# A change to a kernel

A Trainium2 kernel in raw Bass. Each change is traced through the code before it is run; then its result is given, and at the end why.

## The inputs

From the reference program:

~~~python
kernel_name = 'mk_gnn_ffn_d1_gnn_r8_6fe119'
~~~

The reference program's inputs, by name, type and shape:

~~~text
x: float32 [6250, 256]
src: int32 [200000]
dst: int32 [200000]
edge_attr_2: float32 [200000, 2]
L0_gnn_W_forward: float32 [64, 256]
L0_gnn_W_reverse: float32 [64, 256]
L0_gnn_attn_forward: float32 [1, 4, 64]
L0_ffn_gate_w: float32 [256, 16]
L0_ffn_gate_b: float32 [16]
L0_ffn_w1: float32 [16, 256, 512]
L0_ffn_b1: float32 [16, 512]
L0_ffn_w2: float32 [16, 512, 256]
L0_ffn_b2: float32 [16, 256]
L0_ffn_gamma: float32 [256]
L0_ffn_beta: float32 [256]
~~~

## The kernel

This version passes the check below. Parts that the changes do not touch are left out, as marked.

~~~python
from contextlib import ExitStack
import concourse.bass as bass
from concourse import mybir
F32 = mybir.dt.float32
BF16 = mybir.dt.bfloat16
I32 = mybir.dt.int32
U32 = mybir.dt.uint32
ALU = mybir.AluOpType
ACT = mybir.ActivationFunctionType
AX = mybir.AxisListType
ds = bass.ds
P = 128
# ... lines 13 to 16 left out
NT = -(-N // P)
# ... lines 18 to 22 left out
PARTS = [0, 3] + list(range(6, NT, 6)) + [NT]
NPART = len(PARTS) - 1
assert all(p % TRIPLE == 0 for p in PARTS[:-1])
MOST = max(b - a for a, b in zip(PARTS, PARTS[1:]))
assert NG * U == NT and NG % 2 == 1
EDGES = 200000
K = 8
CHUNK = K * P
RING = 4
EARLY = 3
NCH = -(-EDGES // (CHUNK * RING)) * RING
NIT = NCH // RING
# ... lines 35 to 40 left out
HOT = 3
NF = HOT * (NIT - 1)
# ... lines 43 to 47 left out
LEAD = 2
EXTRA = 8192
assert HOT <= EARLY < RING and NF % 3 == 0 and HALF <= NT - 2 * GP and KU * HEADS * W <= 512
MAXWIN = NP // W
MSG = HD + 1
COLS = HD + HEADS
ROW = 2 * COLS
# ... lines 55 to 63 left out
NJ = (2 * N + E * (P - 1)) // P + 1
# ... lines 65 to 73 left out
def after(eng, sem, count):
    if isinstance(count, int) and count <= 0:
        return
    eng.wait_ge(sem, count)
def settle(eng, turns):
    eng.sem_inc(turns, 1)
# ... lines 80 to 84 left out
def groups(eng, step):
    step(0)
    with eng.Fori(1, NG - 1) as i:
        step(i)
    step(NG - 1)
def alternate(eng, step):
    step(0, 0, 0)
    step(1, 1, 0)
    with eng.Fori(1, NG // 2) as k:
# ... lines 94 to 96 left out
def unrolled(eng, step):
    for i in range(NG):
        step(i, i % 2, i // 2)
def build(nc, x, src, src_hot, src_hot_t, dst, attr, w_fwd, w_rev, w_fwd_t, w_rev_t, attn_t, gate_w, gate_b,
          w1, b1, w2, b2, gamma, beta, out):
    table = nc.dram_tensor("node_table", (NP, ROW), F32).ap()
    keys = nc.dram_tensor("hot_keys", (HOT + NF, P), F32).ap()
    dispatched = nc.dram_tensor("dispatched", (SLOTS, XROW), F32).ap()
# ... lines 105 to 158 left out
def stage_edges(nc, tensors, g):
    block = g["block"]
    x, src, dst, attr, table, dispatched = (g[n] for n in ("x", "src", "dst", "attr", "table", "dispatched"))
    ident, ones, eps, iota_w, token_rows, acc, run_max, neg_shift = (
        g[n] for n in ("ident", "ones", "eps", "iota_w", "token_rows", "acc", "run_max", "neg_shift"))
    with ExitStack() as edges:
        esb, _, esem = tensors(edges)
        attr_all = esb("attr_all", [P, 2, NCH * K])
# ... lines 167 to 169 left out
        before = esb("before", [1, NCH], I32)
        behind = esb("behind", [P, NU])
        third = esb("third", [P, 3, NF])
        key = esb("key", [P, HOT, P])
        group_first = esb("group_first", [P, GP])
        key_ready = esem("keys_loaded")
        early_rows = esem("early_rows_gathered")
        s_x, hot_rows, keys = (g[n] for n in ("s_x", "hot_rows", "keys"))
        over_x = token_rows[:, :, :].rearrange("p t d -> p (t d)").bitcast(BF16)
        parts = over_x[:, 0:NT * 3 * ROW].rearrange("p (t m r) -> p t m r", t=NT, m=3)
        onehot = over_x[:, NT * 3 * ROW:NT * 3 * ROW + 2 * GP * P].rearrange("p (v g e) -> p v g e", v=2, g=GP)
        assert NT * 3 * ROW + 2 * GP * P <= 2 * NT * D and 3 * ROW * 2 <= D * 4
        index = esb("index", [P, RING, K], I32)
        rows = esb("rows", [P, RING, K, ROW])
        index_ready = [esem(f"index_ready{s}") for s in range(RING)]
        gathered = [esem(f"gathered{s}") for s in range(RING)]
        prepared = esem("edges_prepared")
        def gather(pool, s, ks, done):
            for k in ks:
                pool.indirect_dma_start(out=rows[:, s, k, :], out_offset=None, in_=table,
                                        in_offset=bass.IndirectOffsetOnAxis(ap=index[:, s, k:k + 1], axis=0))\
                    .then_inc(done, 16)
        with ExitStack() as ctx:
            sb, ps, sem = tensors(ctx)
            dst_i = dst_rel[:, :].bitcast(I32)
            attn_sb = sb("attn_sb", [HD, HEADS])
            w_all = sb("w_all", [P, KC, ROW])
            stats = sb("stats", [P, 2, MOST, 6])
            mv = sb("mv", [P, 3, MOST, 2])
            rstd = sb("rstd", [P, 4, MOST])
            lohi = sb("lohi", [P, 2, NU])
            x_tr = lohi[:, :, :].rearrange("p m n -> p (m n)")[:, 0:3 * 2 * D]\
                .rearrange("p (v w c n) -> p v w c n", v=3, w=2, c=KC)
            tab = rows[:, 0:EARLY, :, :].rearrange("p s k r -> p (s k r)")[:, 0:4 * MOST * ROW]\
                .rearrange("p (v u r) -> p v u r", v=4, u=MOST)
            spare = attr_all[:, :, :].rearrange("p d c -> p (d c)")
# ... lines 206 to 212 stand in the diff
            lohi_c = sb("lohi_c", [P, 2, 7])
            row = [lohi[0:1, 0, :], lohi[0:1, 1, :], behind[0:1, :]]
            chunk = rows[:, EARLY:RING, :, :].rearrange("p s k r -> p (s k r)")[0:1, 0:5 * NCH]\
                .rearrange("p (m c) -> p m c", m=5)
            span = before
            small = sb("small", [1, 16])
            p_xt = ps("p_xt", [P, 3, 512])
            p_tab = ps("p_tab", [P, 3, 512])
            p_a = ps("p_a", [P, 512])
            p_b = ps("p_b", [P, 512])
            p_c = p_xt[:, 2, :]
            p_d = p_tab[:, 2, :]
            s_edge = sem("destinations_and_edge_weights_loaded")
            s_w = sem("weights_loaded")
            s_ident = sem("ident_ready")
            s_chain = sem("dve_steps")
            s_eps = sem("eps_ready")
            s_bn = sem("stats_ready")
            s_mv = sem("mean_var_ready")
            s_sd = sem("deviation_ready")
            s_rstd = sem("rstd_ready")
            s_xt = sem("x_transposed")
            s_xtc = sem("x_t_copied")
            s_tab = sem("table_tile_done")
            s_tabc = [sem("table_tiles_copied_act"), sem("table_tiles_copied_dve")]
            s_max = sem("table_max_taken")
            s_stored = [sem(f"table_stored{v}") for v in range(4)]
            s_part = sem("table_parts_act")
            s_wp = sem("weight_steps_pe")
            s_wd = sem("weight_steps_dve")
            s_mp = sem("ranges_and_maxima_moved")
            s_lohi = sem("range_steps")
            s_ten = sem("maxima_columns")
            s_tenc = sem("maxima_reduced")
            s_shift = sem("shift_value")
            s_init = sem("pool_steps")
            s_hot = sem("one_hot_sources_moved")
            part_of = [max(i for i in range(NPART) if PARTS[i] <= t) for t in range(NT)]
            pairs = -(-NT // 2)
            triples = -(-NT // TRIPLE)
            def pair(q):
                return range(2 * q, min(2 * q + 2, NT))
            def triple(j):
                return range(TRIPLE * j, min(TRIPLE * j + TRIPLE, NT))
            def by_act(j):
                return j % 3 == 2
            def copied(n):
# ... lines 260 to 266 stand in the diff
                    act_steps += 1
                    high_at[i] = act_steps
# ... lines 269 to 282 stand in the diff
            @block.sync
            def _(sp):
                def load(i):
                    sp.dma_start(token_rows[:, PARTS[i]:PARTS[i + 1], 0:D], rows_of(x, i)).then_inc(s_x[i % 4], 16)
                for d, (nat, tr) in enumerate(((g["w_fwd"], g["w_fwd_t"]), (g["w_rev"], g["w_rev_t"]))):
                    sp.dma_start(w_nat[:, d, :], nat).then_inc(s_w, 16)
                    sp.dma_start(w_all[:, :, d * COLS:d * COLS + HD],
                                 tr.rearrange("(c p) f -> p c f", p=P)).then_inc(s_w, 16)
                sp.dma_start(attn_sb[:, :], g["attn_t"]).then_inc(s_w, 16)
                for i in range(NPART):
                    after(sp, s_x[i % 4], 16 * (i // 4))
                    load(i)
                    if i == 1:
                        sp.dma_start(hot_key[0:NF // 3, :, :].bitcast(I32),
                                     g["src_hot"].rearrange("(a b) p -> a b p", b=3)).then_inc(s_hot, 16)
                        sp.dma_start(third[:, 0, :].bitcast(I32), g["src_hot_t"]).then_inc(s_hot, 16)
                sp.dma_start(dst_i[:, :], dst).then_inc(s_edge, 16)
                for s in range(RING):
                    sp.dma_start(index[:, s, :], src[s]).then_inc(index_ready[s], 16)
                for i in range(NPART):
                    for copies, n in copied_part(i):
# ... lines 304 to 315 stand in the diff
                pool.wait_ge(s_init, 1)
                pool.affine_select(out=ident[:, :], in_=ident[:, :], compare_op=ALU.not_equal, fill=1.0,
                                   base=0, pattern=[[-1, P]], channel_multiplier=1).then_inc(s_ident, 1)
                pool.memset(ones[:, :], 1.0).then_inc(s_ident, 1)
                pool.iota(iota_w[:, :], pattern=[[1, W]], base=0, channel_multiplier=0,
                          allow_small_or_imprecise_dtypes=True).then_inc(s_ident, 1)
                pool.iota(group_first[:, :], pattern=[[P, GP]], base=0, channel_multiplier=1,
                          allow_small_or_imprecise_dtypes=True).then_inc(s_ident, 1)
                pool.memset(acc[:, 1:HEADS, :], 0.0).then_inc(s_init, 1)
                pool.wait_ge(s_hot, 32)
                source = hot_key[0:NF // 3, :, :]
                late = [hot_late[0:NF // 3, m, :, :] for m in range(2)]
                pool.tensor_copy(source, source.bitcast(I32)).then_inc(s_init, 1)
                pool.tensor_copy(third[:, 0, :], third[:, 0, :].bitcast(I32)).then_inc(s_init, 1)
                pool.wait_ge(s_init, 4)
                for m in range(2):
                    pool.tensor_scalar(late[m], source, float((m + 1) * GP * P), float(GP * P), ALU.is_ge, ALU.mult)\
                        .then_inc(s_init, 1)
                for m in range(2):
                    pool.tensor_scalar(third[:, m + 1, :], third[:, 0, :], float((m + 1) * GP * P), None, ALU.is_ge)\
                        .then_inc(s_init, 1)
                pool.wait_ge(s_init, 8)
                pool.tensor_tensor(source, source, late[0], ALU.subtract).then_inc(s_init, 1)
                pool.tensor_scalar(third[:, 0, :], third[:, 1, :], -1.0, 1.0, ALU.mult, ALU.add).then_inc(s_init, 1)
                pool.wait_ge(s_init, 10)
                pool.tensor_tensor(source, source, late[1], ALU.subtract).then_inc(s_init, 1)
                pool.tensor_tensor(third[:, 1, :], third[:, 1, :], third[:, 2, :], ALU.subtract).then_inc(s_init, 1)
                def part_of_parts(i, m):
# ... lines 344 to 365 stand in the diff
                    gather(pool, s, [KG], early_rows)
                for s in range(EARLY):
                    pool.wait_ge(index_ready[s], 16)
                    gather(pool, s, range(KG if s < HOT else K), gathered[s])
            @block.scalar
            def _(act):
                def copy(q):
                    n = len(pair(q))
                    act.wait_ge(s_xt, q + 1)
                    if q >= 3:
                        act.wait_ge(s_tab, (2 * q - 5) // TRIPLE + 1)
                    act.activation(x_tr[:, q % 3, 0:n, :, :].rearrange("p w c n -> p (w c n)"),
                                   p_xt[:, q % 3, 0:n * D], ACT.Copy).then_inc(s_xtc, 1)
                def table_copy(j):
                    i = part_of[TRIPLE * j]
                    act.wait_ge(s_tab, j + 1)
# ... lines 382 to 389 stand in the diff
                        last = act.activation(tab[:, i % 4, u, :], p_tab[:, j % 3, m * ROW:(m + 1) * ROW], ACT.Copy,
                                              scale=rstd[:, i % 4, u:u + 1])
                    last.then_inc(s_tabc[0], 1)
                def deviation(i):
                    n = PARTS[i + 1] - PARTS[i]
                    act.wait_ge(s_mv, i + 1)
                    if i >= 4:
                        for copies, m in copied_part(i - 4):
                            act.wait_ge(copies, m)
                    act.activation(rstd[:, i % 4, 0:n], mv[:, i % 3, 0:n, 1], ACT.Sqrt, bias=eps[:, 0:1])\
                       .then_inc(s_sd, 1)
                def high(i):
                    for copies, n in copied_part(i):
                        act.wait_ge(copies, n)
# ... lines 404 to 412 stand in the diff
                for q in range(pairs):
                    copy(q)
                    if q < 2:
                        deviation(q)
                        deviated = q + 1
                    while given < triples and -(-(TRIPLE * given + 1) // 2) + 2 <= q:
                        table_copy(given)
                        given += 3
                    if q >= 2 and deviated < NPART and 2 * q >= PARTS[deviated - 1]:
                        deviation(deviated)
                        deviated += 1
                    if kept < NPART and 2 * q >= PARTS[kept + 1] + 6:
                        high(kept)
                        if kept >= 2:
                            middle(kept - 2)
                        kept += 1
                while deviated < NPART:
                    deviation(deviated)
                    deviated += 1
                while given < triples:
                    table_copy(given)
                    given += 3
                for i in range(kept, NPART + 2):
                    if i < NPART:
                        high(i)
                    if i >= 2:
                        middle(i - 2)
            @block.tensor
            def _(pe):
                pe.wait_ge(s_ident, 1)
# ... lines 443 to 449 left out
                last.then_inc(s_wp, 1)
# ... lines 451 to 459 left out
                def product(t):
# ... lines 461 to 467 left out
                    for c in range(KC):
                        last = pe.matmul(p_tab[:, j % 3, m * ROW:(m + 1) * ROW], x_tr[:, q % 3, t % 2, c, :],
# ... lines 470 to 475 left out
                for c in range(KC):
                    last = pe.matmul(p_b[:, 0:ROW], ones[:, :], w_all[:, c, :], start=(c == 0), stop=(c == KC - 1))
                last.then_inc(s_wp, 1)
# ... lines 479 to 515 left out
            def _(dve):
# ... lines 517 to 525 left out
                dve.wait_ge(s_wp, 1)
                for d in range(2):
                    last = dve.tensor_copy(w_all[:, :, d * COLS + HD:(d + 1) * COLS],
                                           p_a[:, 2 * d * HEADS:2 * (d + 1) * HEADS]
                                           .rearrange("p (c h) -> p c h", c=KC))
                last.then_inc(s_wd, 1)
                link(dve.memset(stats[:, :, :, :], 0.0))
                dve.wait_ge(s_wp, 2)
                dve.scalar_tensor_tensor(out=w_all[:, :, :], in0=p_b[:, 0:ROW].unsqueeze(1)
                                         .broadcast_to([P, KC, ROW]), scalar=-1.0 / D, in1=w_all[:, :, :],
                                         op0=ALU.mult, op1=ALU.add).then_inc(s_wd, 1)
                by_unit = dst_rel[:, :].rearrange("p (c k) -> p c k", k=KU)
                def statistics(i, first, last):
                    dve.wait_ge(s_x[i % 4], 16 * (i // 4 + 1))
                    if first == 0:
                        after(dve, s_mv, i - 1)
                    for u in range(first, last):
                        dve.bn_stats(stats[:, i % 2, u, :], token_rows[:, PARTS[i] + u, :]).then_inc(s_bn, 1)
                def aggregate(i):
                    n = PARTS[i + 1] - PARTS[i]
                    dve.wait_ge(s_bn, PARTS[i + 1])
                    after(dve, s_sd, i - 2)
                    for u in range(n):
                        last = dve.bn_aggr(mv[:, i % 3, u, :], stats[:, i % 2, u, :])
                    last.then_inc(s_mv, 1)
                def inverse(i):
                    n = PARTS[i + 1] - PARTS[i]
                    dve.wait_ge(s_sd, i + 1)
                    dve.reciprocal(rstd[:, i % 4, 0:n], rstd[:, i % 4, 0:n]).then_inc(s_rstd, 1)
                def table_copy(j):
                    i, n = part_of[TRIPLE * j], len(triple(j))
                    u = TRIPLE * j - PARTS[i]
                    dve.wait_ge(s_tab, j + 1)
# ... lines 559 to 566 stand in the diff
                       .then_inc(s_tabc[1], 1)
                def largest(i):
# ... lines 569 to 579 stand in the diff
                    statistics(i, 0, PARTS[i + 1] - PARTS[i])
                    aggregate(i)
                inverse(0)
                for i in range(NPART):
                    mine = [j for j in range(PARTS[i] // TRIPLE, -(-PARTS[i + 1] // TRIPLE)) if not by_act(j)]
                    coming = PARTS[i + 3] - PARTS[i + 2] if i + 2 < NPART else 0
                    half = coming // 2
                    if coming:
                        statistics(i + 2, 0, half)
                    if mine:
                        table_copy(mine[0])
                    if i + 1 < NPART:
                        inverse(i + 1)
                    if coming:
                        statistics(i + 2, half, coming)
                        aggregate(i + 2)
                    for j in mine[1:]:
# ... lines 597 to 603 stand in the diff
                dve.wait_ge(s_edge, 16)
                link(dve.tensor_copy(dst_rel[:, :], dst_i[:, :]))
                dve.tensor_reduce(lohi[:, 0, :], by_unit, AX.X, ALU.min).then_inc(s_lohi, 1)
                dve.tensor_reduce(lohi[:, 1, :], by_unit, AX.X, ALU.max).then_inc(s_lohi, 1)
                dve.wait_ge(s_edge, 32)
                for d in range(2):
                    dve.tensor_reduce(ten[:, 8 + d:9 + d], attr_all[:, d, :], AX.X, ALU.max,
                                      apply_absolute_value=True).then_inc(s_ten, 1)
                dve.wait_ge(s_mp, 1)
                for m, (of, op) in enumerate(((p_xt, ALU.min), (p_tab, ALU.max))):
                    dve.tensor_reduce(lohi_c[0:UB, m, :], of[0:UB, :, :].rearrange("p a (b q) -> p (a b) q", q=P)
                                      [:, 0:7, :], AX.X, op).then_inc(s_lohi, 1)
                dve.wait_ge(s_mp, 2)
                dve.tensor_reduce(ten_max[:, :], p_d[0:10, 0:P], AX.X, ALU.max).then_inc(s_tenc, 1)
                dve.wait_ge(s_mp, 3)
                for m, of in enumerate((p_xt, p_tab)):
                    dve.tensor_copy(row[m][:, 0:4 * UB], of[0:1, 0, 0:4 * UB])
                    dve.tensor_copy(row[m][:, 4 * UB:NU], of[0:1, 1, 0:3 * UB]).then_inc(s_lohi, 1)
                dve.wait_ge(s_lohi, 6)
                by_chunk = [row[m].rearrange("p (c u) -> p c u", u=UPC) for m in range(3)]
                base, most, widest, count, until = (chunk[:, m, :] for m in range(5))
                dve.tensor_copy(firsts[:, :], row[0])
                dve.tensor_reduce(base, by_chunk[0], AX.X, ALU.min)
                link(dve.tensor_reduce(most, by_chunk[1], AX.X, ALU.max))
                link(dve.tensor_tensor(by_chunk[2], by_chunk[0], base.unsqueeze(2).broadcast_to([1, NCH, UPC]),
                                       ALU.subtract))
                dve.sem_inc(s_lohi, 1)
                link(dve.tensor_tensor(row[1], row[1], row[0], ALU.subtract))
                link(dve.tensor_reduce(widest, by_chunk[1], AX.X, ALU.max))
                link(dve.tensor_scalar(widest, widest, float(W), None, ALU.is_ge))
                link(dve.tensor_tensor(most, most, base, ALU.subtract))
# ... lines 635 to 641 left out
                link(dve.tensor_tensor(until, until, count, ALU.subtract))
# ... lines 643 to 647 left out
                for h, (lo_b, behind_b) in enumerate(((p_a, p_c), (p_b, p_tab[:, 1, :]))):
                    half = slice(h * (NU // 2), (h + 1) * (NU // 2))
                    dve.tensor_tensor(by_unit[:, half, :], by_unit[:, half, :],
                                      lo_b[:, 0:NU // 2].unsqueeze(2).broadcast_to([P, NU // 2, KU]),
                                      ALU.subtract)
# ... lines 653 to 662 left out
                dve.wait_ge(s_init, 2)
                dve.tensor_copy(neg_shift[:, :], p_d[:, 2 * P:2 * P + 1]).then_inc(prepared, 1)
        with ExitStack() as ctx:
# ... lines 666 to 710 left out
            def chunks(eng, begin, step, begun=0):
# ... lines 712 to 714 left out
                with eng.Fori(1, NIT - 1) as it:
# ... lines 716 to 723 left out
            def arrived(c, s, it):
                return 16 * (K * it + (K_LAST if final(c) else K) if s >= HOT else KG * (it + 1))
            def all_rows(eng, c, s, it):
                eng.wait_ge(gathered[s], arrived(c, s, it))
                if s < HOT and isinstance(it, int) and it == 0:
                    eng.wait_ge(early_rows, 16 * HOT)
                elif s < HOT:
                    eng.wait_ge(hot_kept, 2 * (fill_of(s, it) + 1))
            def fill_of(s, it):
                return (it - 1) * HOT + s
            def coming(s, it, ahead):
                t, jt = (s + ahead) % RING, it + (s + ahead) // RING
                if t >= HOT or isinstance(jt, int) and not 0 < jt < NIT:
                    return None
                return fill_of(t, jt), t, jt
            def last_in_place(f, s):
                return f - (1, 3, 2)[s]
            def load(eng, ap, most):
                return nc.values_load_multi_w_load_instructions(
                    ap, engines=[eng.engine], min_val=0, max_val=most)[1]
# ... lines 744 to 752 left out
            def _(sp):
                def step(c, s, it, _):
                    after(sp, gathered[s], 16 * (K if s >= HOT else KG) * it)
                    if s < HOT:
                        sp.wait_ge(early_rows, 16 * HOT)
                    sp.dma_start(index[:, s, :], src[c] if isinstance(c, int)
                                 else src[ds(c, 1)].rearrange("a p k -> (a p) k")).then_inc(index_ready[s], 16)
                    if s == 1:
                        sp.wait_ge(hot_built, 2 * HOT * it)
                        sp.dma_start(key[:, :, :], keys[ds(it * HOT, HOT), :].partition_broadcast(P))\
# ... lines 763 to 765 left out
            def _(pool):
                def step(c, s, it, _):
# ... lines 768 to 771 left out
                    gather(pool, s, range(KG if s < HOT else K_LAST if final(c) else K), gathered[s])
                pool.wait_ge(prepared, 1)
                chunks(pool, lambda it: None, step, EARLY)
            @block.scalar
            def _(act):
                def step(c, s, it, _):
                    v = s % 2
                    after(act, rows_used, c)
                    act.activation(attr_p, attr_all[:, :, ds(c * K, K)], ACT.Copy)\
                       .then_inc(attr_ready, 1)
                    all_rows(act, c, s, it)
                    after(act, msg_ready, c - 1)
                    for k in range(K):
                        last = act.activation(p_part[:, v, k, :], rows[:, s, k, COLS:COLS + HD], ACT.Copy,
                                              scale=attr_all[:, 1, ds(c * K + k, 1)])
                    last.then_inc(rev_part, 1)
                    act.wait_ge(score_ready, c + 1)
                    after(act, val_ready, c)
                    act.activation(ex_p, score[:, v, :, :], ACT.Exp, bias=neg_shift[:, 0:1])\
                       .then_inc(exp_ready, 1)
                    if coming(s, it, 1):
                        keep_first(c + 1, *coming(s, it, 1))
                def keep_first(c, f, s, it):
                    act.wait_ge(hot_rows, f + 1)
                    after(act, rows_used, c - RING + 1)
                    act.activation(rows[:, s, KG, :], p_hot[:, s % 2, 0:ROW], ACT.Copy, scale=third[:, 0, ds(f, 1)])\
                       .then_inc(hot_third, 1)
                act.wait_ge(prepared, 1)
                act.wait_ge(s_init, 12)
                chunks(act, lambda it: None, step)
            @block.tensor
            def _(pe):
# ... lines 804 to 809 stand in the diff
                    sum_units(pe, p_win[:, :], hot_ex[:, :, :, :], UPC).then_inc(summed, 1)
                    with pe.If(loaded[s] > EXTRA - 1):
                        ahead, = load(pe, before[:, ds(c, 1)], NCH * (MAXWIN + 1))
                        with pe.Fori(0, loaded[s] >> 13) as j:
# ... lines 814 to 821 stand in the diff
                    for gr in ORDER:
                        if gr in (0, ORDER[HALF]):
                            pe.wait_ge(hot_built, 2 * (HOT + f) + 1 + (gr > 0))
                        width = len(range(gr, NT, GP))
                        for m in range(3):
                            last = pe.matmul(p_hot[:, s % 2, 0:width * ROW], onehot[:, s % 2, gr, :],
                                             parts[:, gr:NT:GP, m, :], start=(gr == 0 and m == 0),
                                             stop=(gr == ORDER[-1] and m == 2))
                    last.then_inc(hot_rows, 1)
                pe.wait_ge(s_init, parts_done)
                chunks(pe, begin, step)
            @block.vector
            def _(dve):
                def begin(it):
                    return load(dve, extras[:, ds(it * RING, RING)], EXTRA * (MAXWIN + 2))
                def first_of(word):
                    return nc.s_assert_within(word & (EXTRA - 1), 0, NP - 1)
                def add_window(psum, node):
                    to = acc[:, :, ds(node, W)]
# ... lines 841 to 846 stand in the diff
                    dve.tensor_tensor(part[:, :, :], rows[:, s, :, 0:COLS],
                                      attr_p[:, 0, :].unsqueeze(2).broadcast_to([P, K, COLS]), ALU.mult)\
                       .then_inc(fwd_part, 1)
                    dve.tensor_tensor(rev_p, rows[:, s, :, COLS + HD:ROW],
                                      attr_p[:, 1, :].unsqueeze(2).broadcast_to([P, K, HEADS]), ALU.mult)\
                       .then_inc(rows_used, 1)
                    if isinstance(c, int) and c == 0:
                        dve.wait_ge(s_iota, 1)
                    after(dve, val_ready, c)
                    dve.tensor_tensor(hot[:, :, :],
                                      dst_rel[:, ds(c * K, K)].unsqueeze(2).broadcast_to([P, K, W]),
                                      iota_p.unsqueeze(1).broadcast_to([P, K, W]), ALU.is_equal)\
                       .then_inc(hot_ready, 1)
                    dve.wait_ge(fwd_part, c + 1)
                    dve.wait_ge(rows_used, c + 1)
                    dve.tensor_tensor(raw[:, :, :], part[:, :, HD:COLS], rev_p, ALU.add).then_inc(raw_ready, 1)
                    dve.wait_ge(raw_ready, c + 1)
                    dve.scalar_tensor_tensor(out=score[:, v, :, :], in0=raw[:, :, :], scalar=0.2, in1=raw[:, :, :],
                                             op0=ALU.mult, op1=ALU.max).then_inc(score_ready, 1)
                    if not isinstance(c, int) or c > 0:
                        finish(c - 1, (s - 1) % RING)
                    dve.wait_ge(score_ready, c + 1)
                    after(dve, max_taken, c)
                    real = K_LAST if final(c) else K
                    dve.tensor_tensor(run_max[:, 0:real, :], run_max[:, 0:real, :], score[:, v, 0:real, :], ALU.max)\
                       .then_inc(max_taken, 1)
                    dve.wait_ge(rev_part, c + 1)
                    after(dve, summed, c)
                    dve.tensor_tensor(msg[:, :, 0:HD], part[:, :, 0:HD], p_part[:, v, :, :], ALU.add)\
                       .then_inc(msg_ready, 1)
                    dve.wait_ge(hot_ready, c + 1)
                    dve.wait_ge(exp_ready, c + 1)
                    dve.tensor_tensor(
                        hot_ex[:, :, :, :],
                        hot[:, :, :].unsqueeze(2).broadcast_to([P, K, HEADS, W]),
# ... lines 882 to 889 stand in the diff
                    dve.wait_ge(key_ready, 16 * it)
                    if not (isinstance(it, int) and it == 1 and s < 2):
                        dve.wait_ge(hot_rows, last_in_place(f, s) + 1)
                    for a, b in ((0, HALF), (HALF, GP)):
                        dve.tensor_tensor(onehot[:, s % 2, a:b, :],
                                          key[:, s, :].unsqueeze(1).broadcast_to([P, b - a, P]),
                                          group_p[:, a:b].unsqueeze(2).broadcast_to([P, b - a, P]), ALU.is_equal)\
                           .then_inc(hot_built, 1)
                def keep_others(f, s, it):
                    dve.wait_ge(hot_third, f + 1)
                    row = rows[:, s, KG, :]
                    for m in range(1, 3):
                        after(dve, hot_kept, 2 * f + m - 1)
                        dve.scalar_tensor_tensor(out=row, in0=p_hot[:, s % 2, m * ROW:(m + 1) * ROW],
                                                 scalar=third[:, m, ds(f, 1)], in1=row, op0=ALU.mult, op1=ALU.add)\
                           .then_inc(hot_kept, 1)
                def finish(c, s):
                    words = load(dve, firsts[:, ds(c * UPC, UPC)], NP - 1)
                    dve.wait_ge(summed, c + 1)
                    for u in range(UPC):
                        after(dve, added, c * UPC + u)
                        add_window(p_win[0:MSG, u * HEADS * W:(u + 1) * HEADS * W], words[u])\
                            .then_inc(added, 1)
                def extra_windows(c, s, word):
                    with dve.If(word > EXTRA - 1):
                        ahead, = load(dve, before[:, ds(c, 1)], NCH * (MAXWIN + 1))
                        here = dst_rel[:, ds(c * K, K)]
                        dve.tensor_scalar(rel_x[:, :], here, float(W), FAR, ALU.is_lt, ALU.mult)
                        dve.tensor_copy(iota_x[:, :], iota_w[:, :])
                        dve.drain()
# ... lines 920 to 943 left out
                dve.sem_inc(hot_built, 2 * HOT)
# ... lines 945 to 948 left out
                dve.wait_ge(s_init, 12)
                chunks(dve, begin, step)
                finish(NCH - 1, RING - 1)
def stage_nodes(nc, tensors, g):
# ... lines 953 to 963 left out
    with ExitStack() as ctx:
# ... lines 965 to 994 left out
        spare = sb("spare", [P, E * NT + (2 + E) * NJ])
        many = spare[:, 0:E * NT].rearrange("p (e t) -> p e t", e=E)
        start, row_f = (spare[:, E * NT + m * NJ:E * NT + (m + 1) * NJ] for m in range(2))
        ntile = sb("ntile", [P, E])
        ends = sb("ends", [P, E])
        cmp = spare[:, E * NT + 2 * NJ:E * NT + (2 + E) * NJ].rearrange("p (j e) -> p j e", e=E)
# ... lines 1001 to 1048 left out
        def reloaded(i):
            return g["s_x"][(NPART + i) % 4], 16 * ((NPART + i) // 4 + 1)
        @block.sync
        def _(sp):
            sp.dma_start(gate_w_sb[:, :, :], g["gate_w"].rearrange("(c p) e -> p c e", p=P)).then_inc(s_in, 16)
            sp.dma_start(gate_b_sb[:, :], g["gate_b"].partition_broadcast(P)).then_inc(s_in, 16)
            sp.wait_ge(g["hot_rows"], NF)
# ... lines 1056 to 1105 left out
        def _(act):
            act.wait_ge(s_top, 1)
            act.activation(eps4[:, :], top4[:, :], ACT.Exp, bias=neg_shift[0:HEADS, 0:1]).then_inc(s_eps, 1)
            def stage(i, a, b):
                for u in range(a, b):
                    t = i * U + u
                    after(act, s_gt, t - reuse(u, GB, U) + 1)
                    act.activation(staged[:, u % GB, :, :], acc[:, :, ds(t * P, P)], ACT.Copy).then_inc(s_st, 1)
            def totals(i):
                act.wait_ge(s_pre, i + 1)
                after(act, s_slot, STEPS * i)
                act.activation(total[:, :, 1:1 + G], p_n[:, 1, 0:E * G].rearrange("p (e g) -> p e g", g=G),
                               ACT.Copy).then_inc(s_tot, 1)
            def transposed(i):
                for u in range(U):
# ... lines 1121 to 1123 left out
                    act.activation(xt[:, u % 2, :, :],
                                   p_t[:, u % 2, 0:D].rearrange("p (c n) -> p c n", c=KC), ACT.Copy)\
# ... lines 1126 to 1220 left out
        def _(dve):
# ... lines 1222 to 1284 left out
            def best_two(i, v, k):
# ... lines 1286 to 1315 left out
                dve.tensor_tensor(xn[:, v, :, D + 2], best[:, :, 1], best[:, :, 0], ALU.subtract)
# ... lines 1317 to 1355 left out
            link(dve.tensor_tensor(region[:, :], total[:, :, 0], region[:, :], ALU.subtract))
# ... lines 1357 to 1366 left out
            link(dve.tensor_tensor(start[:, :], iota_j[:, :], start[:, :], ALU.subtract))
# ... lines 1368 to 1380 left out
def stage_experts(nc, tensors, g):
# ... lines 1382 to 1387 left out
    with ExitStack() as ctx:
# ... lines 1389 to 1426 left out
        def turns_of(eng, step):
            more, = nc.values_load_multi_w_load_instructions(more_turns[:, :], engines=[eng.engine],
# ... lines 1429 to 1431 left out
            with eng.Fori(1, more + 1) as i:
# ... lines 1433 to 1440 left out
        def load(eng, of, i, first, n, most=E - 1):
            return nc.values_load_multi_w_load_instructions(
                of[:, ds(i * R5 + first, n)], engines=[eng.engine], min_val=0, max_val=most)[1]
# ... lines 1444 to 1513 left out
        def _(act):
            def rows_t(j, u):
                act.wait_ge(s_t, j + 1)
                after(act, s_h, j - 1)
                act.activation(xt[:, u, :, :], p_x[:, u, 0:D].rearrange("p (c n) -> p c n", c=KC), ACT.Copy)\
# ... lines 1519 to 1539 left out
            def own_row(j, r):
                act.wait_ge(s_first, j + 1)
                after(act, s_ys, j - 1)
                act.activation(own[:, r % 2, :], xs[:, r, 0:D], ACT.Copy, scale=is_first[:, r:r + 1])\
# ... lines 1544 to 1593 left out
        def _(dve):
# ... lines 1595 to 1601 left out
            def front(j, r, i, e):
# ... lines 1603 to 1614 left out
                dve.scalar_tensor_tensor(out=change[:, r:r + 1], in0=odds[:, r:r + 1], scalar=1.0,
                                         in1=second[:, r:r + 1], op0=ALU.subtract, op1=ALU.mult)\
# ... lines 1617 to 1631 left out
            def step(j, r, i, last):
                if behind(r, last, 1):
                    e, = load(dve, expert_of_tile, i, r, 1)
                else:
                    e, coming = load(dve, expert_of_tile, i, r, 2)
                    front(j + 1, (r + 1) % R5, i + (r + 1) // R5, coming)
# ... lines 1638 to 1642 left out
    with ExitStack() as ctx:
# ... lines 1644 to 1713 left out
        def _(act):
            def second_rows(n):
                act.wait_ge(s_y0[n % LOADED], loaded(n))
                for m, t in enumerate(tiles[n][on_pool[n]:]):
                    z = first_sum[n] + m
                    after(act, s_zd, z - SUMS + 1)
                    act.activation(p_y1[:, z % SUMS, 0:D], y1[:, n % LOADED, t - spots[n], :], ACT.Copy)\
# ... lines 1721 to 1816 left out
def kernel(**inputs):
# ... lines 1818 to 1824 left out
    attr = np.pad(a["edge_attr_2"], ((0, pad), (0, 0)), mode="edge").reshape(NCH, K, P, 2).transpose(2, 3, 0, 1)
    arrays = {
        "x": np.pad(a["x"], ((0, NP - N), (0, 0))),
        "src": src,
        "src_hot": src.reshape(NIT, RING, P, K)[1:, 0:HOT, :, K - 1].reshape(NF, P),
        "src_hot_t": src.reshape(NIT, RING, P, K)[1:, 0:HOT, :, K - 1].reshape(NF, P).T,
        "dst": dst.reshape(P, NCH * K),
        "attr": attr.reshape(P, 2, NCH * K),
# ... lines 1833 to 1857 left out
~~~

## The check

Each version is built for the chip and then run in the instruction-level simulator with its race detector on. The run must end, and the outputs must be finite and agree with the reference within bounds. A version can fail by a data race, a semaphore race, a deadlock, NaN or inf, wrong values, a read of memory that it has not written, or a refusal by the build. The simulator fills memory that was never written with NaN and refuses most reads of bytes that still belong to an earlier tile. The race detector takes semaphore waits and drains, with what follows from them, as order. Queue order serves between TensorE's matmuls and transposes, except in the row-tile case below; on another engine it does not order a compute instruction's write after an earlier compute instruction's read, whatever the distance. It also counts as data races, when nothing orders them, two engines on one PSUM bank and 32-partition quadrant, reads included; two matmuls from different row tiles of one tiling mode into one bank and quadrant; and two Pool instructions in which different Q7 cores both read or both write the same 16 partitions, the cores being counted from each operand's start partition. A wait on an engine's compute instruction covers its earlier compute instructions. Most reads of SBUF or PSUM bytes last written under another tensor's name are refused, padding included.

## Change 1, to the kernel above

~~~diff
--- before.py
+++ after.py
@@ -206,7 +206,6 @@
             hot_key = spare[:, 0:3 * P].rearrange("p (b e) -> p b e", b=3)
             hot_late = spare[:, 3 * P:9 * P].rearrange("p (m b e) -> p m b e", m=2, b=3)
             w_nat = spare[0:HD, 9 * P:9 * P + 2 * D].rearrange("p (d n) -> p d n", d=2)
-            rest = spare[:, 9 * P:9 * P + 2 * MOST * ROW].rearrange("p (v u r) -> p v u r", v=2, u=MOST)
             tab_max = sb("tab_max", [P, 2, HEADS])
             ten = sb("ten", [P, 10])
             ten_max = sb("ten_max", [10, 1])
@@ -260,7 +259,17 @@
                 return (s_tabc[0], n // 3), (s_tabc[1], n - n // 3)
             def copied_part(i):
                 return copied(-(-PARTS[i + 1] // TRIPLE))
-            high_at, mid_at, rest_at, low_at = {}, {}, {}, {}
+            high_at, mid_at, low_at = {}, {}, {}
+            score_at, largest_at, rest_at, max_steps = {}, {}, {}, 0
+            for i in range(NPART + 1):
+                if i:
+                    score_at[i - 1], largest_at[i - 1] = max_steps + 1, max_steps + 2
+                    max_steps += 2
+                if i >= 2:
+                    max_steps += 1
+                    rest_at[i - 2] = max_steps
+            max_steps += 1
+            rest_at[NPART - 1] = max_steps
             act_steps, pool_steps = 0, 12
             for i in range(NPART + 2):
                 if i < NPART:
@@ -269,14 +278,18 @@
                 if i >= 2:
                     act_steps += 1
                     mid_at[i - 2] = act_steps
-            for i in range(NPART + 1):
-                if i < NPART:
-                    pool_steps += 1
-                    rest_at[i] = pool_steps
-                if i >= 1:
-                    pool_steps += 1
-                    low_at[i - 1] = pool_steps
+            for i in range(NPART):
+                pool_steps += 1
+                low_at[i] = pool_steps
             parts_done = pool_steps
+            def rest_of(i):
+                return tab[:, i % 4, 0:PARTS[i + 1] - PARTS[i], :]
+            def take_high(eng, i):
+                eng.wait_ge(s_stored[i % 4], 16 * (i // 4 + 1))
+                eng.wait_ge(s_part, high_at[i])
+                eng.wait_ge(s_max, largest_at[i])
+                eng.tensor_tensor(rest_of(i), rest_of(i), parts[:, PARTS[i]:PARTS[i + 1], 0, :], ALU.subtract)\
+                   .then_inc(s_max, 1)
             def rows_of(dram, i):
                 a, b = PARTS[i], PARTS[i + 1]
                 return dram[a * P:b * P, :].rearrange("(u p) d -> p u d", p=P)
@@ -304,12 +317,15 @@
                         sp.wait_ge(copies, n)
                     sp.dma_start(rows_of(table, i), tab[:, i % 4, 0:PARTS[i + 1] - PARTS[i], :])\
                       .then_inc(s_stored[i % 4], 16)
-                sp.wait_ge(s_init, 12)
-                sp.dma_start(keys[HOT:HOT + NF, :].rearrange("(a b) p -> a b p", b=3), hot_key[0:NF // 3, :, :]).then_inc(s_hot, 16)
-                sp.wait_ge(s_hot, 48)
-                sp.wait_ge(s_init, parts_done)
-                sp.wait_ge(s_edge, 16)
-                sp.dma_start(attr_all[:, :, :], attr).then_inc(s_edge, 16)
+                    if i == 2:
+                        sp.wait_ge(s_init, 12)
+                        sp.dma_start(keys[HOT:HOT + NF, :].rearrange("(a b) p -> a b p", b=3),
+                                     hot_key[0:NF // 3, :, :]).then_inc(s_hot, 16)
+                    if i == 3:
+                        sp.wait_ge(s_hot, 48)
+                        sp.wait_ge(s_wp, 1)
+                        sp.wait_ge(s_edge, 16)
+                        sp.dma_start(attr_all[:, :, :], attr).then_inc(s_edge, 16)
             @block.gpsimd
             def _(pool):
                 pool.memset(ident[:, :], 0.0).then_inc(s_init, 1)
@@ -344,22 +360,16 @@
                     return parts[:, PARTS[i]:PARTS[i + 1], m, :]
                 def low(i):
                     pool.wait_ge(s_part, mid_at[i])
-                    pool.wait_ge(s_init, rest_at[i])
-                    pool.tensor_tensor(part_of_parts(i, 2), rest[:, i % 2, 0:PARTS[i + 1] - PARTS[i], :],
-                                       part_of_parts(i, 1), ALU.subtract).then_inc(s_init, 1)
+                    pool.wait_ge(s_max, rest_at[i])
+                    pool.tensor_tensor(part_of_parts(i, 2), rest_of(i), part_of_parts(i, 1), ALU.subtract)\
+                        .then_inc(s_init, 1)
                 for i in range(NPART):
-                    n = PARTS[i + 1] - PARTS[i]
-                    pool.wait_ge(s_part, high_at[i])
-                    if i >= 2:
-                        pool.wait_ge(s_init, low_at[i - 2])
-                    pool.tensor_tensor(rest[:, i % 2, 0:n, :], tab[:, i % 4, 0:n, :], part_of_parts(i, 0),
-                                       ALU.subtract).then_inc(s_init, 1)
-                    if i >= 1:
-                        low(i - 1)
-                low(NPART - 1)
+                    if i == NPART - 1:
+                        take_high(pool, i)
+                    low(i)
                 for v in range(4):
                     pool.wait_ge(s_stored[v], 16 * ((NPART + 3 - v) // 4))
-                pool.wait_ge(s_max, 2 * NPART)
+                pool.wait_ge(s_max, max_steps)
                 pool.wait_ge(s_init, parts_done)
                 for s in range(HOT):
                     pool.wait_ge(index_ready[s], 16)
@@ -382,8 +392,8 @@
                     act.wait_ge(s_rstd, i + 1)
                     if i >= 4:
                         act.wait_ge(s_stored[i % 4], 16 * (i // 4))
-                        act.wait_ge(s_max, 2 * (i - 3))
-                        act.wait_ge(s_init, rest_at[i - 4])
+                        act.wait_ge(s_max, rest_at[i - 4])
+                        act.wait_ge(s_init, low_at[i - 4])
                     for t in triple(j):
                         u = t - PARTS[i]
                         m = t % TRIPLE
@@ -404,9 +414,8 @@
                     act.activation(parts[:, PARTS[i]:PARTS[i + 1], 0, :], tab[:, i % 4, 0:PARTS[i + 1] - PARTS[i], :],
                                    ACT.Copy).then_inc(s_part, 1)
                 def middle(i):
-                    act.wait_ge(s_init, rest_at[i])
-                    act.activation(parts[:, PARTS[i]:PARTS[i + 1], 1, :], rest[:, i % 2, 0:PARTS[i + 1] - PARTS[i], :],
-                                   ACT.Copy).then_inc(s_part, 1)
+                    act.wait_ge(s_max, rest_at[i])
+                    act.activation(parts[:, PARTS[i]:PARTS[i + 1], 1, :], rest_of(i), ACT.Copy).then_inc(s_part, 1)
                 act.wait_ge(s_eps, 1)
                 act.activation(ten_max[:, :], eps[0:10, :], ACT.Sqrt, bias=eps[0:10, 0:1])
                 deviated, given, kept = 0, 2, 0
@@ -559,8 +568,8 @@
                     dve.wait_ge(s_rstd, i + 1)
                     if i >= 4:
                         dve.wait_ge(s_stored[i % 4], 16 * (i // 4))
-                        dve.wait_ge(s_max, 2 * (i - 3))
-                        dve.wait_ge(s_init, rest_at[i - 4])
+                        dve.wait_ge(s_max, rest_at[i - 4])
+                        dve.wait_ge(s_init, low_at[i - 4])
                     dve.tensor_tensor(tab[:, i % 4, u:u + n, :],
                                       p_tab[:, j % 3, 0:n * ROW].rearrange("p (u r) -> p u r", r=ROW),
                                       rstd[:, i % 4, u:u + n].unsqueeze(2).broadcast_to([P, n, ROW]), ALU.mult)\
@@ -569,11 +578,11 @@
                     n = PARTS[i + 1] - PARTS[i]
                     for copies, m in copied_part(i):
                         dve.wait_ge(copies, m)
-                    after(dve, s_max, 2 * i)
+                    after(dve, s_max, score_at[i] - 1)
                     scores = tab[:, i % 4, 0:n, :].rearrange("p u (d c) -> p d c u", d=2)[:, :, HD:COLS, :]
                     dve.tensor_reduce(ten[:, 0:8].rearrange("p (d h) -> p d h", d=2), scores, AX.X, ALU.max,
                                       apply_absolute_value=True).then_inc(s_max, 1)
-                    dve.wait_ge(s_max, 2 * i + 1)
+                    dve.wait_ge(s_max, score_at[i])
                     dve.tensor_tensor(tab_max[:, :, :], tab_max[:, :, :],
                                       ten[:, 0:8].rearrange("p (d h) -> p d h", d=2), ALU.max).then_inc(s_max, 1)
                 for i in range(2):
@@ -597,7 +606,10 @@
                         table_copy(j)
                     if i:
                         largest(i - 1)
+                    if i >= 2:
+                        take_high(dve, i - 2)
                 largest(NPART - 1)
+                take_high(dve, NPART - 2)
                 dve.wait_ge(s_max, 2 * NPART)
                 dve.tensor_copy(ten[:, 0:8], tab_max[:, :, :].rearrange("p d h -> p (d h)")).then_inc(s_ten, 1)
                 dve.wait_ge(s_tab, triples)
@@ -804,6 +816,8 @@
                 def begin(it):
                     return load(pe, extras[:, ds(it * RING, RING)], EXTRA * (MAXWIN + 2))
                 def step(c, s, it, loaded):
+                    if coming(s, it, LEAD):
+                        fetch(*coming(s, it, LEAD))
                     pe.wait_ge(msg_ready, c + 1)
                     pe.wait_ge(val_ready, c + 1)
                     after(pe, added, UPC * c)
@@ -814,8 +828,6 @@
                             pe.wait_ge(x_hot, ahead + j + 1)
                             sum_units(pe, p_x, hot_ex_x[:, :, :, :], 1).then_inc(x_summed, 1)
                         pe.nop()
-                    if coming(s, it, LEAD):
-                        fetch(*coming(s, it, LEAD))
                 def fetch(f, s, it):
                     if not (isinstance(it, int) and it == 1 and s < 2):
                         pe.wait_ge(hot_kept, 2 * (last_in_place(f, s) + 1))
@@ -841,6 +853,8 @@
                     return dve.tensor_tensor(to, to, psum.rearrange("p (h w) -> p h w", h=HEADS), ALU.add)
                 def step(c, s, it, loaded):
                     v = s % 2
+                    if coming(s, it, LEAD):
+                        build_hot(*coming(s, it, LEAD))
                     all_rows(dve, c, s, it)
                     dve.wait_ge(attr_ready, c + 1)
                     after(dve, msg_ready, c)
@@ -882,8 +896,6 @@
                         ex_p.unsqueeze(3).broadcast_to([P, K, HEADS, W]), ALU.mult)\
                        .then_inc(val_ready, 1)
                     extra_windows(c, s, loaded[s])
-                    if coming(s, it, LEAD):
-                        build_hot(*coming(s, it, LEAD))
                     if coming(s, it, 1):
                         keep_others(*coming(s, it, 1))
                 def build_hot(f, s, it):
~~~

### Trace

1. Hunks in order.
- `rest` (a region of `spare`) is removed.
- `score_at`, `largest_at` and `rest_at` are renumbered on `s_max`; `low_at` stays on `s_init`. `rest_of` is now the `tab` slot itself, and `take_high` subtracts in place.
- SP: the `keys` store moves to i == 2 and the `attr_all` load to i == 3, with a wait on `s_wp`.
- Pool: only `low` remains, plus `take_high` for the last part; the final wait becomes `max_steps`.
- ACT and DVE `table_copy`: the slot reuse waits become `rest_at` and `low_at`. `middle` reads `rest_of`.
- `largest` waits by the new numbers. DVE calls `take_high(dve, i - 2)` in the loop and `take_high(dve, NPART - 2)` after it.
- PE `fetch` and DVE `build_hot` move to the head of each step.

2. Numbering of `s_max`. With i=1 `score_at[0]`, `largest_at[0]` = 1, 2. With i=2: 3, 4, and `rest_at[0]` = 5. With i=3: 6, 7, and `rest_at[1]` = 8. In general i=k gives 3k-3, 3k-2, 3k-1. Writing N for NPART, the last trip gives `largest_at[N-1]` = 3N-2 and `rest_at[N-2]` = 3N-1, and then `rest_at[N-1]` = 3N. DVE issues `largest(i - 1)` and then `take_high(dve, i - 2)` in its loop, and the pair again after it, so the issue order matches the table.

3. Can Pool's increment of `s_max` mix with DVE's? Pool runs `low(N-2)`, which holds `pool.wait_ge(s_max, rest_at[i])` with 3N-1, before `take_high(pool, N-1)`. All DVE increments are therefore in before Pool's, and value 3N has one source. No semaphore race here.

4. Does the in-place subtraction overwrite `tab` too early? Its readers are the DRAM store, ACT's `high`, and DVE's scores. `take_high` waits on `s_stored[i % 4]`, on `s_part` at `high_at[i]`, and on `s_max` at `largest_at[i]`. All three are covered. Then `middle` and `low` wait on `rest_at[i]`. The next writer of the slot waits on `rest_at[i - 4]` and `low_at[i - 4]`, and `low` itself waits for `mid_at`, so the slot is free.

5. Could those waits form a cycle? ACT's `middle(k-2)` comes with `high(k)` at `2 * q >= PARTS[kept + 1] + 6`. DVE's `take_high(k-2)` sits in trip k, after table copies of part k and `inverse(k+1)`; the latter needs `deviation(k+1)`, which ACT issues at 2q >= PARTS[k], earlier. A table copy by ACT in part i >= 4 comes at about 2q >= PARTS[i]+5, while the `middle(i-4)` it depends on comes at 2q >= PARTS[i-1]+6 = PARTS[i]. That is earlier on the same queue. Some PE lines are left out, but no cycle appears in the printed ones.

6. SP: `s_init` 12 comes from Pool's early steps, which need only `s_hot` 32 from loads already issued. At i == 3, `s_hot` 48 closes the store's read of `hot_key`. `s_init` 12 covers Pool's reads of `hot_late`. `s_wp` 1 is the printed step behind the PE's use of the weights; the lines reading `w_nat` are left out.

7. DVE's tail after the loop reads:
`largest(NPART - 1)`
`take_high(dve, NPART - 2)`
`dve.wait_ge(s_max, 2 * NPART)`
`dve.tensor_copy(ten[:, 0:8], tab_max[...])`.
Formerly `s_max` ended at 2N, so that wait meant the last maximum was complete. Now the last maximum raises `s_max` to 3N-2. Does 2N still imply it? Only if 2N >= 3N-2, thus N <= 2. The `attr_all` load sits under `if i == 3`, and DVE waits `s_edge` 32 for it, so N is at least 4. At N = 4 the wait asks 8 while the maximum gives 10; at N = 10 it asks 20 against 28. The wait is stale.

8. Does something else between them order the two? `largest(N-1)` itself waits `score_at[N-1]` = 3N-3, the reduction before the maximum. `take_high(dve, N-2)` waits on `largest_at[N-2]` = 3(N-1)-2 = 3N-5, on a store of part N-2, and on ACT's `high(N-2)`. None of these follows from the last maximum. No drain stands there.

9. Consequence: the last `dve.tensor_tensor(tab_max, tab_max, ten[:, 0:8], max)` writes `tab_max` and reads `ten[:, 0:8]`; the copy reads `tab_max` and writes `ten[:, 0:8]`. The write of `ten` after an earlier read on the same engine is not ordered by queue order in the check, whatever the distance. The read of `tab_max` also has no wait on its writer. The Trainium skill's VectorE page says the pipeline drain does not make a same-engine read after a write safe; it measured one intervening operation as enough on silicon, yet that is no semaphore order, and the write of `ten` lacks one too.

10. Remaining hunks, the moved hot-row work. `build_hot` for chunk t is now at the head of step t-2 and waits `hot_rows` of `last_in_place`, whose fetch was at PE step t-4 or earlier (for s = 1, f-3 is chunk t-4, fetched at t-6). PE's `fetch` waits `hot_built` from the head of the same DVE step, and `hot_kept` of a chunk no later than t-2, kept at the end of step t-3. Neither needs something later, so no hang.

11. Weighing: the numbering, slot reuse and moved loops hold up in the printed lines. The wait `dve.wait_ge(s_max, 2 * NPART)` no longer covers the last maximum, on every schedule. The forecast is a data race on DVE over `ten` and `tab_max`; values would probably still be right, since the queue runs in order.

Verdict before the run: it fails with a data race (chance of passing: 4 in 100).

### Result

The version failed with a data race.

~~~text
RaceCondition: Single-core race (core 0)
READ(tab_max) without proper synchronization with prior op WRITE(tab_max) which is DVE instruction #156, but this READ is only synchronized with DVE instructions through #155.
Prior Instruction I-1179 : DVE TensorTensor wait:S[table_max_taken]>=27 out=[dt.float32@tab_max_set:[[8, 128], [1, 8]]] in=[dt.float32@tab_max_set:[[8, 128], [1, 8]], dt.float32@ten_set:[[10, 128], [1, 8]]] op=AluOpType.max  update:S[table_max_taken]++1
Current Instruction I-1185 : DVE TensorCopy wait:S[table_max_taken]>=20 out=[dt.float32@ten_set:[[10, 128], [1, 8]]] in=[dt.float32@tab_max_set:[[8, 128], [1, 8]]]  update:S[maxima_columns]++1
~~~

## Trying a fix

Step 7 found it. At NPART = 10, I-1185 waits for 2 * NPART = 20; I-1179, #156, waits for 27 and raises `s_max` to 28. Waiting for `rest_at[NPART - 2]` = 29 counts every DVE increment, leaving only Pool's 30, itself ordered after 29.

~~~diff
--- before.py
+++ after.py
@@ -611,5 +611,5 @@
                 largest(NPART - 1)
                 take_high(dve, NPART - 2)
-                dve.wait_ge(s_max, 2 * NPART)
+                dve.wait_ge(s_max, rest_at[NPART - 2])
                 dve.tensor_copy(ten[:, 0:8], tab_max[:, :, :].rearrange("p d h -> p (d h)")).then_inc(s_ten, 1)
                 dve.wait_ge(s_tab, triples)
~~~

The copy of `tab_max` into `ten` now follows the last maximum, so both the read of `tab_max` and the overwrite of `ten` are ordered. Step 29 comes from `take_high(dve, NPART - 2)`, already ahead in the DVE queue, so no new cycle arises. The remaining risk is a fault hidden behind this one, in the earlier `attr_all` load or the moved `fetch` and `build_hot`, where some lines are left out. Chance of passing: 85 in 100.

The patched version passed the check.

The run confirms that the renumbered wait ends the reported race and that the check shows no hidden fault; the patched version was not run on a chip. The patch cures the fault with slightly more order than needed: by the count 28 would do, and 29 also holds the copy until `take_high(dve, NPART - 2)` completes. The printed lines show no other stale wait on `s_max`. The moved loads and loops were not tested alone.

## Why change 1 failed

The check takes a semaphore wait as order only for the events that its count includes and what those come after; a drain would also serve, but DVE queue order does not. In the passing kernel only `largest` raised `s_max`, twice per part, so the total `2 * NPART` meant that the last maximum was done. The new `take_high` raises the same semaphore between those steps, and the old total is already reached at `rest_at[5]`.

On a chip the outcome is unclear. The Trainium skill's VectorE page calls a same-engine read after a write unsafe without a semaphore, yet measured that one intervening DVE op removes the stale read, and `take_high(dve, NPART - 2)` issues one in between.

The trace in hindsight. Step 7 decided it, and its example of N = 10 is the kernel's own count. Step 8 correctly found that only the reduction is covered.

Step 9's second hazard, the copy's write of `ten` after the maximum's read, is real by the stated rule, but the message names only `tab_max`; the patched version orders both. Step 6 rested on left-out lines for `w_nat`, and step 5 partly on left-out PE lines. The later pass is consistent with both, and with steps 3, 4 and 10, for the simulator only. Step 11's guess that the values would be right was not tested, since the failing run stopped at the race. Its reason, that the queue runs in order, is too weak: step 9 had already noted that a same-engine read after a write is not made safe by that alone.

To carry over. When a change adds increments to an existing semaphore, recount every wait on it, those outside the changed lines included: a total such as `2 * NPART` can be met before the event it used to mean.
